# A change to a kernel

A Trainium2 kernel in raw Bass. Each change is traced through the code before it is run; then its result is given, and at the end why.

## The inputs

The reference program's inputs, by name, type and shape:

~~~text
L0_attn_x: float32 [16, 256, 128]
L0_attn_w_norm: float32 [128]
L0_attn_W_in: float32 [128, 384]
L0_attn_lambda_log: float32 [128]
L0_attn_W_out: float32 [128, 128]
L0_ffn_weight: float32 [128, 128]
L0_ffn_disha: float32 [64, 128]
L1_attn_time_mix_k: float32 [128]
L1_attn_time_mix_v: float32 [128]
L1_attn_time_mix_r: float32 [128]
L1_attn_time_decay: float32 [128]
L1_attn_time_first: float32 [128]
L1_attn_Wk: float32 [128, 128]
L1_attn_Wv: float32 [128, 128]
L1_attn_Wr: float32 [128, 128]
L1_attn_Wo: float32 [128, 128]
L1_attn_ln_w: float32 [128]
L1_attn_ln_b: float32 [128]
L1_ffn_ln1_w: float32 [128]
L1_ffn_ln1_b: float32 [128]
L1_ffn_ln2_w: float32 [128]
L1_ffn_ln2_b: float32 [128]
L1_ffn_conv_w: float32 [128, 1, 3]
L1_ffn_attn_w: float32 [128, 384]
L1_ffn_proj_w: float32 [128, 128]
L1_ffn_router_w: float32 [128, 4]
L1_ffn_expert_wv: float32 [4, 128, 1024]
L1_ffn_expert_proj: float32 [4, 512, 128]
~~~

## The kernel

This version passes the check below. Parts that the changes do not touch are left out, as marked.

~~~python
from contextlib import ExitStack
import concourse.bass as bass
from concourse import mybir
# ... lines 4 to 9 stand in the diff
ds = bass.ds
P = 128
B, T, C = 16, 256, 128
TOK = B * T
NT = TOK // P
CH = 512
NCH = TOK // CH
TPC = CH // P
SPC = CH // T
# ... lines 19 to 24 stand in the diff
K_PART = (0, 1, 2, 0, 1, 0)
MAX_ROW = 96
LANES = 4
PARAMS = ["w_norm", "lambda_log", "mix_k", "mix_v", "mix_r", "decay", "first", "ln_w", "ln_b",
          "ln1_w", "ln1_b", "ln2_w", "ln2_b", "conv0", "conv1", "conv2"]
GROUPS = ((0, 0, 4), (0, 4, 4), (1, 0, 8), (0, 8, 4), (0, 12, 4), (1, 8, 8))
NG = len(GROUPS)
NS = 12
class Signal:
    def __init__(self, sem, per=1):
        self.sem, self.per = sem, per
    def start(self, eng):
        eng.sem_inc(self.sem, 2 * self.per)
    def done(self, c, n=None):
        return (c + 2) * self.per + (self.per if n is None else n)
    def freed(self, c):
        return (c + 1) * self.per
class Fixed:
    def __init__(self, sem):
        self.sem = sem
class Lanes:
    def __init__(self, sems, per):
        self.sems, self.per = sems, per
    def start(self, eng):
        for s in self.sems:
            eng.sem_inc(s, self.per)
    def wait_done(self, eng, u, turn):
        eng.wait_ge(self.sems[u], (turn + 2) * self.per)
    def wait_freed(self, eng, u, turn):
        eng.wait_ge(self.sems[u], (turn + 1) * self.per)
def run_steps(eng, n, step, lag, period=2):
    lo = (lag + period - 1) // period * period
    hi = lo + (n - lo) // period * period
    def fixed(s):
        step(s, lambda l: (s - l, (s - l) % period, (s - l) // period), lambda l: 0 <= s - l < n)
    for s in range(lo):
        fixed(s)
    if hi > lo:
        with eng.Fori(0, (hi - lo) // period) as i:
            for w in range(lo, lo + period):
                step(i * period + w,
                     lambda l: (i * period + (w - l), (w - l) % period, i + (w - l) // period),
# ... lines 67 to 75 stand in the diff
                part(c, c % 2, c // 2)
def in_turn(eng, n, parts, period=2):
    def step(s, at, live):
        for lag, part in parts:
            if live(lag):
# ... lines 81 to 90 stand in the diff
        def sem(name):
            return ctx.enter_context(nc.semaphore(name))
        def signal(name, per=1):
            return Signal(sem(name), per)
        X = sb("X", [P, NT, C])
        XRES = sb("XRES", [P, NT, C])
        Y = sb("Y", [P, NT, C])
        V = sb("V", [P, NT, C])
        XA = V
        bn = sb("bn", [P, NT, 6])
        mean, var, half = (sb(k, [P, NT]) for k in ("mean", "var", "half"))
# ... lines 102 to 113 left out
        W_proj = sb("W_proj", [P, C])
        W_router = sb("W_router", [P, E])
        ident = sb("ident", [P, P])
        ident_b = sb("ident_b", [P, P], BF16)
        rope = sb("rope", [P, 2, T])
        masks = sb("masks", [P, 2, P])
        masks_b = sb("masks_b", [P, 2, 4, P], BF16)
        pick = sb("pick", [P, E])
# ... lines 122 to 125 left out
        ones = sb("ones", [P, T])
        xs = sb("xs", [P, 2, TPC, C])
        xT = sb("xT", [P, 2, CH])
        ta, tr, gv, ga, rv, uu, y = (sb(k, [P, 2, CH]) for k in ("ta", "tr", "gv", "ga", "rv", "uu", "y"))
# ... lines 130 to 132 left out
        hc = ga
        rot = mix
        full, rem = rv, uu
        kq = Y[:].rearrange("p n c -> p (n c)").bitcast(BF16)[:, 0:2 * 2 * 3 * CH].rearrange(
# ... lines 137 to 144 stand in the diff
        Pt = mix[:].rearrange("p u n t -> p (u n t)")[:, 0:2048].rearrange("p (u n) -> p u n", u=2)
        M = sb("M", [P, 2, 2, H])
        mp = hp[:].rearrange("p u s t -> p (u s t)").bitcast(BF16)[0:H, 0:LANES * 2 * T].rearrange(
# ... lines 148 to 163 stand in the diff
        prep_act = sem("prep_act")
        prep_pool = sem("prep_pool")
        N_POOL = 7
        stat_v = sem("stat_v")
        s_xs = signal("s_xs")
        s_new = signal("s_new")
        s_res = signal("s_res")
        s_tr = signal("s_tr")
        s_xT = signal("s_xT")
        s_out = signal("s_out")
        s_mmA = signal("s_mmA", 3)
        s_actA = signal("s_actA", 5)
# ... lines 176 to 180 left out
        s_mmC = signal("s_mmC", 3)
        s_sig = signal("s_sig")
        s_kvC = signal("s_kvC", 4)
        s_conv = signal("s_conv", 3)
        s_mmD = signal("s_mmD", 5)
        s_rot = signal("s_rot", 4)
        s_full = signal("s_full", 2)
        s_hi = signal("s_hi", 4)
        s_lo = signal("s_lo", 4)
        s_v = signal("s_v")
        s_st = Lanes([sem(f"s_st{u}") for u in range(2)], 32)
        s_ldst = Lanes([sem(f"s_ldst{u}") for u in range(LANES)], 16 * 12)
        s_mrow = Lanes([sem(f"s_mrow{u}") for u in range(LANES)], 32)
        s_use = signal("s_use")
        s_S = signal("s_S", NS)
        s_max = signal("s_max", NS)
        s_mT = signal("s_mT")
        s_mp = signal("s_mp", 2)
        s_ST = signal("s_ST", NG)
        s_exp = signal("s_exp", NG)
        s_pv = signal("s_pv", NG)
        s_yr = signal("s_yr", 2)
        s_yT = signal("s_yT", 2)
# ... lines 204 to 229 stand in the diff
                  .then_inc(ld_x[c], 16)
            def store_parts(c, u, turn):
                for n in range(2):
# ... lines 233 to 238 stand in the diff
                           max(s_ST.per * (b - LANES + 3), 1))
                for n, (dst, split) in enumerate(((QS, Q_PART), (KS, K_PART))):
                    for k, part in enumerate(split):
                        sp.dma_start(
                            dst[D * k:D * (k + 1), u, :, :],
                            qk_dram[n, part, :, ds(b * T, T)].rearrange("(h d) t -> d h t", d=D),
                        ).then_inc(s_ldst.sems[u], 16)
            def max_rows(b, u, turn):
                sp.wait_ge(s_mp.sem, s_mp.done(b))
                for r in range(2):
                    sp.dma_start(QS[MAX_ROW + r:MAX_ROW + r + 1, u, :, :], mp[:, u, r, :])\
                      .then_inc(s_mrow.sems[u], 16)
# ... lines 251 to 264 stand in the diff
            for s in (s_rv, s_dif, s_vx, s_full, s_sum):
                s.start(pool)
            fills = ((ones[:], 1.0), (hp[:], 0.0), (stack_q[:], 0.0), (stack_k[:], 0.0), (Vx[:], 0.0),
                     (KS[MAX_ROW:MAX_ROW + 2, :, :, :], 1.0), (Vx[:, :, :, :, D:D + 1], 1.0))
            for n, (to, value) in enumerate(fills):
                if n:
                    pool.wait_ge(prep_pool, n)
                pool.memset(to, value).then_inc(prep_pool, 1)
            def gates(c, u, turn):
                pool.wait_ge(s_actA.sem, s_actA.done(c, 5))
                pool.wait_ge(s_uu.sem, s_uu.freed(c))
                pool.tensor_tensor(rv[:, u, :], tr[:, u, :], gv[:, u, :], ALU.mult).then_inc(s_rv.sem, 1)
            def shift(c, u, turn):
                pool.wait_ge(s_xT.sem, s_xT.done(TR0["C"] + c))
# ... lines 279 to 288 left out
            def spread_values(b, u, turn):
                pool.wait_ge(s_pv.sem, s_pv.freed(b))
                for kb in range(2):
                    ins = pool.tensor_copy(
                        Vx[:, u % 2, kb, :, 0:D],
                        V[:, ds(b * 2 + kb, 1), :].rearrange("p o (h d) -> p (o h) d", h=H))
                ins.then_inc(s_vx.sem, 1)
            pool.wait_ge(s_v.sem, s_v.done(NCH - 1))
            in_turn(pool, B, [(0, spread_values)])
            def add_streams(c, u, turn):
# ... lines 299 to 314 stand in the diff
            nc.scalar.activation(lam[:, 0:1], par("lambda_log"), ACT.Tanh, scale=0.5).then_inc(prep_act, 1)
            nc.scalar.activation(dec[:, 0:1], par("decay"), ACT.Tanh, scale=0.5).then_inc(prep_act, 1)
            def copy_turned(stage, users):
                def part(c, u, turn):
                    act.wait_ge(s_tr.sem, s_tr.done(TR0[stage] + c))
                    for sig, value in users:
                        act.wait_ge(sig.sem, value(c))
                    nc.scalar.copy(xT[:, u, :], ps[:, 0, :]).then_inc(s_xT.sem, 1)
                return part
            def scale_turned(stage, dst, w, b, users):
                def part(c, u, turn):
                    act.wait_ge(s_tr.sem, s_tr.done(TR0[stage] + c))
                    for sig, value in users:
                        act.wait_ge(sig.sem, value(c))
                    src, to = ps[:, 0, :], dst[:, u]
                    if dst is hp:
                        src, to = src.rearrange("p (s t) -> p s t", s=SPC), hp[:, u, :, 2:T + 2]
                    nc.scalar.activation(to, src, ACT.Identity, bias=par(b), scale=par(w)).then_inc(s_xT.sem, 1)
                return part
# ... lines 334 to 364 left out
            def attend(s, at, live):
# ... lines 366 to 368 left out
                for g in range(NG):
                    act.wait_ge(s_ST.sem, s_ST.done(b, g + 1))
                    act.wait_ge(s_pv.sem, s_pv.done(b, g - 1))
                    nc.scalar.activation(Pt[:, g % 2, :].rearrange("p (k n) -> p k n", k=2),
                                         ps[:, 2 + 2 * (g % 2):4 + 2 * (g % 2), :], ACT.Exp,
                                         scale=SCALE).then_inc(s_exp.sem, 1)
                    if g in (3, 5):
                        half = 0 if g == 3 else 1
                        act.wait_ge(s_pv.sem, s_pv.done(b, 3 * half + 3))
                        act.wait_ge(s_yT.sem, s_yT.done(b, half - 1))
# ... lines 379 to 399 stand in the diff
            def take_stats(src, c):
                for j in range(TPC):
                    dve.bn_stats(bn[:, tiles(c, j), :].rearrange("p o s -> p (o s)"),
                                 src[:, tiles(c, j), :].rearrange("p o c -> p (o c)"))
            links = [0]
            def link(*made):
                links[0] += 1
                made[-1].then_inc(stat_v, 1)
                dve.wait_ge(stat_v, links[0])
            def factors(stage, part):
# ... lines 410 to 431 left out
                    link(dve.scalar_tensor_tensor(out=r, in0=w, scalar=1.5, in1=r, op0=ALU.add, op1=ALU.mult))
                if stage in "AC":
                    link(dve.tensor_scalar(rp1[:, t], r1[:, t], 1.0, None, ALU.add),
                         dve.tensor_tensor(mr[:, t], mean[:, t], r1[:, t], ALU.mult))
# ... lines 436 to 445 stand in the diff
                        return
                    for j in range(TPC):
                        x = source[stage][:, tiles(c, j), :].rearrange("p o c -> p (o c)")
                        to = XRES[:, tiles(c, j), :].rearrange("p o c -> p (o c)")
                        if stage == "D":
                            ins = dve.tensor_scalar(to, x, mean[:, tiles(c, j)], r1[:, tiles(c, j)],
                                                    ALU.subtract, ALU.mult)
                        else:
                            ins = dve.tensor_scalar(to, x, rp1[:, tiles(c, j)], mr[:, tiles(c, j)],
                                                    ALU.mult, ALU.subtract)
                    ins.then_inc(s_res.sem, 1)
                return part
            def add_product(stage):
                k0 = NEW0[stage]
                to = XA if stage == "F" else X
                def part(c, u, turn):
                    dve.wait_ge(s_out.sem, s_out.done(k0 + c))
                    kept = X if stage == "B" else XRES
                    if stage != "B":
                        dve.wait_ge(s_res.sem, s_res.done(RES0[stage] + c))
                    dve.tensor_tensor(to[:, ds(c * TPC, TPC), :], ps[:, 7, :].rearrange("p (t c) -> p t c", t=TPC),
# ... lines 467 to 474 stand in the diff
                take_stats(X, c)
                if (c + 1) % (NCH // 2) == 0:
                    factors("A", c // (NCH // 2))
            dve.wait_ge(ld_w, 16 * N_W)
            dve.wait_ge(prep_act, 3)
            dve.wait_ge(prep_pool, 1)
            dve.tensor_scalar(W_in[:], W_in[:], par("w_norm"), None, ALU.mult).then_inc(prep, 1)
            dve.tensor_scalar(lam[:, 1:2], lam[:, 0:1], -0.5, -0.5, ALU.mult, ALU.add).then_inc(prep, 1)
            dve.tensor_scalar(dec[:, 1:2], dec[:, 0:1], 0.5, 0.5, ALU.mult, ALU.add).then_inc(prep, 1)
            dve.wait_ge(prep, 3)
            dve.tensor_scalar(W_out[:], W_out[:], lam[:, 1:2], None, ALU.mult).then_inc(prep, 1)
# ... lines 486 to 494 left out
                dve.wait_ge(s_out.sem, s_out.freed(NEW0["A"] + c))
# ... lines 496 to 521 left out
                dve.wait_ge(s_out.sem, s_out.freed(NEW0["C"] + c))
                dve.tensor_tensor(y[:, u, :], sk[:, u, :], rg[:, u, :], ALU.mult).then_inc(s_kvC.sem, 1)
            def convolve(c, u, turn):
                dve.wait_ge(s_xT.sem, s_xT.done(TR0["D"] + c))
# ... lines 526 to 541 left out
            def low_parts(c, u, turn):
                s_st.wait_freed(dve, u, turn)
                for n in range(2):
                    dve.wait_ge(s_hi.sem, s_hi.done(c, 2 * n + 1))
                    dve.tensor_tensor(rem[:, n, :], full[:, n, :], kq[:, u, n, 0, :], ALU.subtract)\
                        .then_inc(s_lo.sem, 1)
                    dve.wait_ge(s_hi.sem, s_hi.done(c, 2 * n + 2))
                    dve.tensor_tensor(kq[:, u, n, 2, :], rem[:, n, :], kq[:, u, n, 1, :], ALU.subtract)\
                        .then_inc(s_lo.sem, 1)
            dense([("A", 0, scale_inputs("A")), ("A", 2, recur), ("A", 3, add_product("A")),
                   ("B", 0, scale_inputs("B")), ("B", 1, add_product("B")),
                   ("C", 0, scale_inputs("C")), ("C", 1, mixes), ("C", 2, states), ("C", 3, add_product("C")),
                   ("D", 0, scale_inputs("D")), ("D", 1, convolve), ("D", 2, rotations), ("D", 2, low_parts)])
# ... lines 555 to 560 stand in the diff
                    dve.wait_ge(s_mT.sem, s_mT.freed(b))
                if n < 4:
                    to, src = M[:, u, 0, 4 * n:4 * n + 4], ps[:, n % 2, :].rearrange("p (h k) -> p h k", h=4)
                else:
                    h = 2 * (n - 4)
                    to, src = M[:, u, 1, h:h + 2], ps[:, n % 2, :].rearrange("p (h k) -> p h k", h=2)
                dve.tensor_reduce(to, src, AX_X, ALU.max).then_inc(s_max.sem, 1)
            def normalise(b, half):
                u = half
                dve.wait_ge(s_yT.sem, s_yT.done(b, half + 1))
# ... lines 571 to 580 left out
            def minus_max(b, u, turn):
# ... lines 582 to 585 left out
                dve.scalar_tensor_tensor(out=mp[:, u, 1, :], in0=ps[0:H, 7, 0:T], scalar=-1.0,
                                         in1=mp[:, u, 0, :], op0=ALU.mult, op1=ALU.subtract)\
                    .then_inc(s_mp.sem, 1)
            def attend(s, at, live):
                for n in range(NS):
                    if live(0):
                        b, u, _ = at(0)
                        maximum(b, u % 2, n)
                    if n == 2 and live(2):
                        normalise(at(2)[0], 1)
                if live(1):
                    normalise(at(1)[0], 0)
# ... lines 598 to 658 stand in the diff
                k0 = NEW0[stage]
                def part(c, u, turn_):
                    ready(c)
                    pe.wait_ge(s_new.sem, s_new.done(k0 + c - 1))
                    for j in range(TPC):
                        ins = pe.matmul(ps[:, 7, j * C:(j + 1) * C], a[:, u, j * P:(j + 1) * P], w[:],
                                        start=(j == 0), stop=True, skip_group_check=True)
                    ins.then_inc(s_out.sem, 1)
                return part
            pe.wait_ge(ld_w, 16 * N_W)
            pe.wait_ge(prep, 7)
            def project_a(c, u, turn_):
                pe.wait_ge(s_xT.sem, s_xT.done(TR0["A"] + c))
# ... lines 672 to 682 left out
            def project_d(c, u, turn_):
# ... lines 684 to 689 left out
                for j in range(TPC):
                    ins = pe.matmul(ps[:, 5, j * C:(j + 1) * C], hc[:, u, j * P:(j + 1) * P], W_v[:],
                                    start=(j == 0), stop=True, skip_group_check=True)
                ins.then_inc(s_mmD.sem, 1)
            def weights_there(c, u, turn_):
                if c == 0:
                    pe.wait_ge(ld_w2, 16 * N_W2)
            dense([("A", 0, turn("A")), ("A", 1, project_a),
                   ("A", 3, product("A", y, W_out, lambda c: pe.wait_ge(s_y.sem, s_y.done(c)))),
                   ("B", 0, turn("B")),
                   ("B", 1, product("B", xT, W_ffn, lambda c: pe.wait_ge(s_xT.sem, s_xT.done(TR0["B"] + c)))),
# ... lines 701 to 707 stand in the diff
                if n < 4:
                    pe.matmul(bank, ident_b[:], masks_b[:, 0].rearrange("p k c -> p (k c)"), start=True, stop=False,
                              skip_group_check=True)
                    for k in range(4):
                        ins = pe.matmul(bank[:, k * P:(k + 1) * P], QS[0:MAX_ROW, lane, 4 * n + k, 0:P],
                                        KS[0:MAX_ROW, lane, 4 * n + k, 0:P], start=False, stop=True,
                                        skip_group_check=True)
# ... lines 715 to 759 left out
            def attend(s, at, live):
# ... lines 761 to 765 left out
                for g in range(NG):
# ... lines 767 to 773 left out
                    if live(1):
# ... lines 775 to 779 left out
                        if g == 4:
                            pe.wait_ge(s_mp.sem, s_mp.done(b1))
                            turn_outputs(b1, 0)
                    if g == 4 and live(0):
                        b0, lane0, _ = at(0)
                        pe.wait_ge(s_max.sem, s_max.done(b0))
                        if live(1):
                            pe.wait_ge(s_yn.sem, s_yn.done(b1, 1))
                        for q in range(2):
                            ins = pe.transpose(ps[0:H, 7, q * P:(q + 1) * P], M[:, lane0 % 2, q, :], ident[:])
                        ins.then_inc(s_mT.sem, 1)
# ... lines 791 to 830 stand in the diff
    import concourse.bacc as bacc
    from concourse.bass_utils import run_bass_kernel_spmd as run
    g = {k: np.asarray(v) for k, v in inputs.items()}
    L1 = "L1_attn_"
    F = "L1_ffn_"
# ... lines 836 to 841 left out
    freq = (1.0 / np.float32(10000.0) ** (np.arange(0, D, 2, dtype=np.float32) / np.float32(D))).astype(np.float32)
    angle = np.arange(T, dtype=np.float32)[:, None] * freq[None, :]
    angle = np.concatenate([angle, angle], 1).T
# ... lines 845 to 850 stand in the diff
        "params": np.stack(columns, 1),
        "w_in": g["L0_attn_W_in"], "w_out": g["L0_attn_W_out"], "w_ffn": g["L0_ffn_weight"].T,
# ... lines 853 to 862 stand in the diff
    for name, a in arrays.items():
        a = np.ascontiguousarray(a)
        data[f"in_{name}"] = a
# ... lines 866 to 870 left out
~~~

## The check

Each version is built for the chip and then run in the instruction-level simulator with its race detector on. The run must end, and the outputs must be finite and agree with the reference within bounds. A version can fail by a data race, a semaphore race, a deadlock, NaN or inf, wrong values, a read of memory that it has not written, or a refusal by the build. The simulator fills memory that was never written with NaN and refuses most reads of bytes that still belong to an earlier tile.

## Change 1, to the kernel above

~~~diff
--- before.py
+++ after.py
@@ -4,6 +4,7 @@
 F32 = mybir.dt.float32
 BF16 = mybir.dt.bfloat16
 I32 = mybir.dt.int32
+U32 = mybir.dt.uint32
 ALU = mybir.AluOpType
 ACT = mybir.ActivationFunctionType
 AX_X = mybir.AxisListType.X
@@ -19,6 +20,10 @@
 H, D = 16, 8
 E, FF = 4, 512
 FB = FF // P
+GROUPS_G = 2
+GT = NT // GROUPS_G
+GB = GT + E - 1
+NB = GROUPS_G * GB
 LN_EPS, RMS_EPS = 1e-5, 1e-6
 SCALE = float(D) ** -0.5
 Q_PART = (0, 0, 0, 1, 1, 2)
@@ -67,9 +72,9 @@
                      lambda l: True)
     for s in range(hi, n + lag):
         fixed(s)
-START = {"A": 0, "B": NCH + 2, "C": 2 * NCH + 2, "D": 3 * NCH + 4}
+START = {"A": 0, "B": NCH + 2, "C": 2 * NCH + 2, "D": 3 * NCH + 4, "F": 0, "G": NCH // GROUPS_G + 1}
 def dense(parts):
-    for s in range(START["D"] + NCH + 2):
+    for s in range(START["D"] + NCH + 3):
         for stage, lag, part in parts:
             c = s - START[stage] - lag
             if 0 <= c < NCH:
@@ -81,10 +86,12 @@
                 part(*at(lag))
     run_steps(eng, n, step, max(lag for lag, _ in parts), period)
 def model_kernel(nc, x_in, params_in, w_in, w_out, w_ffn, disha2, w_kvr, w_o, w_qk, w_v, w_proj,
-                 w_router, w_up, w_down, ident_in, rope_in, mask_in, pick_in, out):
+                 w_router, w_up, w_down, ident_in, rope_in, mask_in, pick_in, before_in, block_in, out):
     x_tiles = x_in.rearrange("(n p) c -> p n c", p=P)
     out_tiles = out.rearrange("(n p) c -> p n c", p=P)
     qk_dram = nc.dram_tensor("qk_parts", [2, 3, P, TOK], BF16, kind="Internal").ap()
+    sorted_in = nc.dram_tensor("sorted_in", [NB * P, C], F32, kind="Internal").ap()
+    sorted_out = nc.dram_tensor("sorted_out", [NB * P, C], F32, kind="Internal").ap()
     with ExitStack() as ctx:
         def sb(name, shape, dt=F32):
             return ctx.enter_context(nc.sbuf_tensor(name, shape, dt))
@@ -137,8 +144,8 @@
             "p (u n a t) -> p u n a t", u=2, n=2, a=3)
         stack_q = sb("stack_q", [P, LANES * H * T // 2])
         QS = stack_q[:].bitcast(BF16).rearrange("p (l h t) -> p l h t", l=LANES, h=H)
-        W_up = stack_q[:, 0:E * 2 * FF].rearrange("p (e f) -> p e f", e=E)
-        W_down = stack_q[:, E * 2 * FF:E * 3 * FF].rearrange("p (e f c) -> p e f c", e=E, f=FB)
+        W_up = stack_q[:, 0:E * 2 * FF]
+        W_down = stack_q[:, E * 2 * FF:E * 3 * FF]
         stack_k = sb("stack_k", [P, LANES * H * T // 2])
         KS = stack_k[:].bitcast(BF16).rearrange("p (l h t) -> p l h t", l=LANES, h=H)
         Vx = sb("Vx", [P, 2, 2, H, 32])
@@ -148,16 +155,41 @@
             "h (l r t) -> h l r t", l=LANES, r=2)
         yr = xs[:].rearrange("p u t c -> p u (t c)")
         rden = sb("rden", [P, 2, 2, 2, 4])
-        lmax, smax = (sb(k, [P, TPC]) for k in ("lmax", "smax"))
-        eq, pk, oh = (sb(k, [P, TPC, E]) for k in ("eq", "pk", "oh"))
-        sg, glu = ta, tr
+        HN = Y
+        used = [0]
+        def late(*shape):
+            n = 1
+            for k in shape:
+                n *= k
+            a = stack_k[:, used[0]:used[0] + n]
+            used[0] += n
+            if len(shape) == 1:
+                return a
+            names = "abc"[:len(shape)]
+            return a.rearrange(f"p ({' '.join(names)}) -> p {' '.join(names)}",
+                               **{k: v for k, v in zip(names, shape)})
+        hs = late(LANES, C)
+        hT, yo = late(2, C), late(2, C)
+        xTg, sg, glu, gT = ta, tr, gv, ga
+        before = sb("before", [P, P])
+        before_b, ones_b = (sb(k, [P, P], BF16) for k in ("before_b", "ones_b"))
+        block_at = sb("block_at", [P, NB])
+        logits, pk, oh, at4 = (late(NT, E) for _ in range(4))
+        oh_b = late(NT * E // 2).bitcast(BF16).rearrange("p (t e) -> p t e", e=E)
+        lmax, smax, posf = (late(NT) for _ in range(3))
+        pos = late(NT).bitcast(U32)
+        cum = late(E, GT)
+        padded_i = late(E).bitcast(I32)
+        padded, ends, starts = (late(E) for _ in range(3))
+        expf = late(NB)
+        exp_i = late(NB).bitcast(I32)
         ps = ctx.enter_context(nc.psum_tensor("ps", [P, 8, 512], F32))
         def par(name):
             k = PARAMS.index(name)
             return params[:, k:k + 1]
         ld_x = [sem(f"ld_x{c}") for c in range(NCH)]
         ld_w = sem("ld_w")
-        N_W, N_W2 = 6, 9
+        N_W, N_W2 = 6, 11
         ld_w2 = sem("ld_w2")
         ld_e = sem("ld_e")
         prep = sem("prep")
@@ -204,26 +236,31 @@
         s_rden = signal("s_rden", 2)
         s_yn = signal("s_yn", 2)
         s_vx = signal("s_vx")
-        s_yc = signal("s_yc")
         s_sum = signal("s_sum")
-        s_rt = signal("s_rt")
-        s_oh = signal("s_oh", 5)
-        s_up = signal("s_up", 2 * E * FB)
-        s_silu = signal("s_silu", E * FB)
-        s_glu = signal("s_glu", E * FB)
-        s_dn = signal("s_dn", E * FB)
-        s_acc = signal("s_acc", E)
+        zeroed = sem("zeroed")
+        s_turnG, s_xTG, s_rt, s_lg = (signal(k) for k in ("s_turnG", "s_xTG", "s_rt", "s_lg"))
+        s_cnt = sem("s_cnt")
+        route_v = sem("route_v")
+        scattered = [sem(f"scattered{g}") for g in range(GROUPS_G)]
+        gathered = [sem(f"gathered{c}") for c in range(NCH)]
+        s_hs = Lanes([sem(f"s_hs{u}") for u in range(LANES)], 16)
+        s_yo = Lanes([sem(f"s_yo{u}") for u in range(2)], 16)
+        s_bT, s_hT, s_up, s_silu, s_glu, s_gT, s_gTc, s_dn, s_yc = (
+            signal(k) for k in ("s_bT", "s_hT", "s_up", "s_silu", "s_glu", "s_gT", "s_gTc", "s_dn", "s_yc"))
+        s_fin = sem("s_fin")
         stored = sem("stored")
         XS0 = {k: NCH * n for n, k in enumerate("ABCDG")}
-        TR0 = {k: NCH * n for n, k in enumerate("ABCDFG")}
+        TR0 = {k: NCH * n for n, k in enumerate("ABCDF")}
         RES0 = {k: NCH * n for n, k in enumerate("ACF")}
         NEW0 = {k: NCH * n for n, k in enumerate("ABCF")}
         TWICE = "ACD"
         source = {"A": X, "B": X, "C": X, "D": X, "G": XA}
+        ONE_HOT = [6 + g * (17 + E) for g in range(GROUPS_G)]
+        ROUTED = [17 + g * (17 + E) for g in range(GROUPS_G)]
         block = ctx.enter_context(nc.Block())
         @block.sync
         def _(sp):
-            for s in (s_st, s_ldst, s_mrow):
+            for s in (s_st, s_ldst, s_mrow, s_hs, s_yo):
                 s.start(sp)
             for c in range(NCH):
                 sp.dma_start(X[:, c * TPC:(c + 1) * TPC, :], x_tiles[:, c * TPC:(c + 1) * TPC, :])\
@@ -233,6 +270,8 @@
                     sp.wait_ge(s_lo.sem, s_lo.done(c, 2 * n + 2))
                     sp.dma_start(qk_dram[n, :, :, ds(c * CH, CH)].rearrange("a p t -> p a t"),
                                  kq[:, u, n, :, :]).then_inc(s_st.sems[u], 16)
+            sp.wait_ge(prep_pool, 4)
+            sp.dma_start(sorted_in.rearrange("(p n) c -> p (n c)", p=P), stack_q[:, 0:NB * C]).then_inc(zeroed, 16)
             dense([("D", 2, store_parts)])
             def load_stack(b, u, turn):
                 sp.wait_ge(s_ST.sem, s_ST.per * (b - LANES + 3) if not isinstance(b, int) else
@@ -251,14 +290,29 @@
             for u in range(2):
                 s_st.wait_done(sp, u, NCH // 2 - 1)
             sp.wait_ge(prep_pool, N_POOL)
+            sp.wait_ge(zeroed, 16)
             in_turn(sp, B, [(0, load_stack), (2, max_rows)], LANES)
             sp.wait_ge(s_ST.sem, s_ST.done(B - 1))
             sp.dma_start(W_up, w_up).then_inc(ld_e, 16)
             sp.dma_start(W_down, w_down).then_inc(ld_e, 16)
-            def store_out(c, u, turn):
-                sp.wait_ge(s_acc.sem, s_acc.done(c))
-                sp.dma_start(out_tiles[:, ds(c * TPC, TPC), :], XRES[:, ds(c * TPC, TPC), :]).then_inc(stored, 16)
-            in_turn(sp, NCH, [(0, store_out)])
+            def load_block(k, u, turn):
+                sp.wait_ge(s_bT.sem, s_bT.done(k - LANES) if not isinstance(k, int) else max(k - LANES + 3, 1))
+                sp.dma_start(hs[:, u, :], sorted_in[ds(k * P, P), :]).then_inc(s_hs.sems[u], 16)
+            def store_block(k, u, turn):
+                sp.wait_ge(s_yc.sem, s_yc.done(k))
+                sp.dma_start(sorted_out[ds(k * P, P), :], yo[:, u % 2, :]).then_inc(s_yo.sems[u % 2], 16)
+            def blocks(s, at, live):
+                if live(0):
+                    load_block(*at(0))
+                if live(3):
+                    store_block(*at(3))
+            for g in range(GROUPS_G):
+                sp.wait_ge(scattered[g], 16 * GT)
+            run_steps(sp, NB, blocks, 3, LANES)
+            for c in range(NCH):
+                sp.wait_ge(s_fin, c + 1)
+                sp.dma_start(out_tiles[:, c * TPC:(c + 1) * TPC, :], XRES[:, c * TPC:(c + 1) * TPC, :])\
+                  .then_inc(stored, 16)
             sp.wait_ge(stored, 16 * NCH)
         @block.gpsimd
         def _(pool):
@@ -299,16 +353,34 @@
                 pool.wait_ge(s_new.sem, s_new.done(NEW0["F"] + c))
                 pool.tensor_tensor(XRES[:, ds(c * TPC, TPC), :], X[:, ds(c * TPC, TPC), :],
                                    XA[:, ds(c * TPC, TPC), :], ALU.add).then_inc(s_sum.sem, 1)
-            in_turn(pool, NCH, [(0, add_streams)])
+            dense([("F", 1, add_streams)])
+            for g in range(GROUPS_G):
+                if g == 0:
+                    pool.wait_ge(zeroed, 16)
+                pool.wait_ge(route_v, ROUTED[g])
+                for t in range(g * GT, (g + 1) * GT):
+                    pool.indirect_dma_start(
+                        out=sorted_in, out_offset=bass.IndirectOffsetOnAxis(ap=pos[:, t:t + 1], axis=0),
+                        in_=HN[:, t, :], in_offset=None).then_inc(scattered[g], 16)
+            for g in range(GROUPS_G):
+                for u in range(2):
+                    k = (g + 1) * GB
+                    pool.wait_ge(s_yo.sems[u], 16 * (1 + (k + 1 - u) // 2))
+                for t in range(g * GT, (g + 1) * GT):
+                    pool.indirect_dma_start(
+                        out=X[:, t, :], out_offset=None, in_=sorted_out,
+                        in_offset=bass.IndirectOffsetOnAxis(ap=pos[:, t:t + 1], axis=0))\
+                        .then_inc(gathered[t // TPC], 16)
         @block.scalar
         def _(act):
-            for s in (s_xT, s_actA, s_sig, s_hi, s_v, s_exp, s_yr, s_yc, s_silu):
+            for s in (s_xT, s_actA, s_sig, s_hi, s_v, s_exp, s_yr, s_xTG, s_lg, s_hT, s_silu, s_gTc):
                 s.start(act)
             for n, (dst, src) in enumerate((
                     (params[:], params_in), (W_in[:], w_in), (ident[:], ident_in), (W_out[:], w_out),
                     (W_ffn[:], w_ffn), (DISHA[:], disha2), (W_kvr[:], w_kvr), (W_o[:], w_o),
                     (W_qk[:], w_qk), (W_v[:], w_v), (W_proj[:], w_proj), (W_router[:], w_router),
-                    (rope[:], rope_in), (masks[:], mask_in), (pick[:], pick_in))):
+                    (rope[:], rope_in), (masks[:], mask_in), (pick[:], pick_in),
+                    (before[:], before_in), (block_at[:], block_in))):
                 act.dma_start(dst, src).then_inc(ld_w if n < N_W else ld_w2, 16)
             act.wait_ge(ld_w, 16 * N_W)
             nc.scalar.activation(first[:], par("first"), ACT.Exp).then_inc(prep_act, 1)
@@ -379,21 +451,34 @@
                         nc.scalar.copy(yr[:, half, :], ps[:, 6, :]).then_inc(s_yr.sem, 1)
             run_steps(act, B, attend, 1)
             out_f = lambda c: s_out.freed(NEW0["F"] + c)
-            def take_outputs(c, u, turn):
-                act.wait_ge(s_tr.sem, s_tr.freed(TR0["F"] + c))
-                nc.scalar.copy(xs[:, u], Y[:, ds(c * TPC, TPC), :]).then_inc(s_yc.sem, 1)
-            act.wait_ge(s_yn.sem, s_yn.done(B - 1))
-            in_turn(act, NCH, [(0, take_outputs), (1, copy_turned("F", [(s_out, out_f)]))])
-            def act_g(c, u, turn):
-                for n in range(E * FB):
-                    act.wait_ge(s_up.sem, s_up.done(c, 2 * n + 1))
-                    act.wait_ge(s_glu.sem, s_glu.done(c, n - 1))
-                    nc.scalar.activation(sg[:, n % 2, :], ps[:, 2 + n % 2, :], ACT.Silu).then_inc(s_silu.sem, 1)
-            in_turn(act, NCH, [(0, scale_turned("G", xT, "ln2_w", "ln2_b", [(s_up, s_up.freed)])), (1, act_g)])
+            def scale_g(c, u, turn):
+                act.wait_ge(s_turnG.sem, s_turnG.done(c))
+                act.wait_ge(s_rt.sem, s_rt.freed(c))
+                nc.scalar.activation(xTg[:, u, :], ps[:, 1, :], ACT.Identity, bias=par("ln2_b"),
+                                     scale=par("ln2_w")).then_inc(s_xTG.sem, 1)
+            def take_logits(c, u, turn):
+                act.wait_ge(s_rt.sem, s_rt.done(c))
+                nc.scalar.copy(logits[:, c * TPC:(c + 1) * TPC, :],
+                               ps[:, 2 + u, 0:TPC * E].rearrange("p (t e) -> p t e", t=TPC)).then_inc(s_lg.sem, 1)
+            dense([("F", 0, copy_turned("F", [(s_out, out_f)])), ("G", 0, scale_g), ("G", 1, take_logits)])
+            def block_in_(k, u, turn):
+                act.wait_ge(s_bT.sem, s_bT.done(k))
+                act.wait_ge(s_up.sem, s_up.freed(k))
+                nc.scalar.activation(hT[:, u, :], ps[:, 0, 0:P], ACT.Identity, bias=par("ln2_b"),
+                                     scale=par("ln2_w")).then_inc(s_hT.sem, 1)
+            def block_silu(k, u, turn):
+                act.wait_ge(s_up.sem, s_up.done(k))
+                act.wait_ge(s_glu.sem, s_glu.freed(k))
+                nc.scalar.activation(sg[:, u, :], ps[:, 1 + u, :], ACT.Silu).then_inc(s_silu.sem, 1)
+            def block_turned(k, u, turn):
+                act.wait_ge(s_gT.sem, s_gT.done(k))
+                act.wait_ge(s_dn.sem, s_dn.freed(k))
+                nc.scalar.copy(gT[:, u, :], ps[:, 5, :]).then_inc(s_gTc.sem, 1)
+            in_turn(act, NB, [(2, block_turned), (0, block_in_), (1, block_silu)])
         @block.vector
         def _(dve):
             for s in (s_xs, s_new, s_res, s_uu, s_y, s_mix, s_kvC, s_conv, s_rot, s_lo, s_max,
-                      s_mp, s_rden, s_yn, s_oh, s_glu, s_acc):
+                      s_mp, s_rden, s_yn, s_glu, s_yc):
                 s.start(dve)
             def tiles(c, j):
                 return ds(c * TPC + j, 1)
@@ -436,10 +521,12 @@
             def scale_inputs(stage):
                 f = rs if stage in TWICE else r1
                 def part(c, u, turn):
-                    dve.wait_ge(s_tr.sem, s_tr.freed(TR0[stage] + c))
+                    if stage != "G":
+                        dve.wait_ge(s_tr.sem, s_tr.freed(TR0[stage] + c))
                     for j in range(TPC):
                         x = source[stage][:, tiles(c, j), :].rearrange("p o c -> p (o c)")
-                        ins = dve.tensor_scalar(xs[:, u, j, :], x, mean[:, tiles(c, j)],
+                        to = HN[:, c * TPC + j, :] if stage == "G" else xs[:, u, j, :]
+                        ins = dve.tensor_scalar(to, x, mean[:, tiles(c, j)],
                                                 f[:, tiles(c, j)], ALU.subtract, ALU.mult)
                     ins.then_inc(s_xs.sem, 1)
                     if stage in "BG":
@@ -467,8 +554,8 @@
                                       kept[:, ds(c * TPC, TPC), :], ALU.add).then_inc(s_new.sem, 1)
                     dve.drain()
                     take_stats(to, c)
-                    if stage != "F" and (c + 1) % (NCH // 2) == 0:
-                        factors("ABCD"["ABCD".index(stage) + 1], c // (NCH // 2))
+                    if (c + 1) % (NCH // 2) == 0:
+                        factors({"A": "B", "B": "C", "C": "D", "F": "G"}[stage], c // (NCH // 2))
                 return part
             for c in range(NCH):
                 dve.wait_ge(ld_x[c], 16)
@@ -555,6 +642,8 @@
             dve.wait_ge(ld_w2, 16 * N_W2)
             for k in range(4):
                 dve.tensor_copy(masks_b[:, :, k, :], masks[:]).then_inc(prep, 1)
+            dve.tensor_copy(before_b[:], before[:]).then_inc(prep, 1)
+            dve.tensor_copy(ones_b[:], ones[:, 0:P]).then_inc(prep, 1)
             def maximum(b, u, n):
                 dve.wait_ge(s_S.sem, s_S.done(b, n + 1))
                 if n == 0:
@@ -598,61 +687,82 @@
                 if live(0):
                     minus_max(*at(0))
             run_steps(dve, B, attend, 2, LANES)
-            in_turn(dve, NCH, [(0, add_product("F"))])
-            def choose(c, u, turn):
-                dve.wait_ge(s_rt.sem, s_rt.done(c))
-                dve.wait_ge(s_acc.sem, s_acc.done(c - 1))
-                lg = ps[:, 1, 0:TPC * E].rearrange("p (t e) -> p t e", t=TPC)
-                dve.tensor_reduce(lmax[:], lg, AX_X, ALU.max).then_inc(s_oh.sem, 1)
-                dve.wait_ge(s_oh.sem, s_oh.done(c, 1))
-                wide = lambda a: a[:].rearrange("p (t e) -> p t e", e=1).to_broadcast([P, TPC, E])
-                dve.tensor_tensor(eq[:], lg, wide(lmax), ALU.is_equal).then_inc(s_oh.sem, 1)
-                dve.wait_ge(s_oh.sem, s_oh.done(c, 2))
-                dve.tensor_tensor(pk[:], eq[:], pick[:].rearrange("p (t e) -> p t e", t=1).to_broadcast([P, TPC, E]),
-                                  ALU.mult).then_inc(s_oh.sem, 1)
-                dve.wait_ge(s_oh.sem, s_oh.done(c, 3))
-                dve.tensor_reduce(smax[:], pk[:], AX_X, ALU.max).then_inc(s_oh.sem, 1)
-                dve.wait_ge(s_oh.sem, s_oh.done(c, 4))
-                dve.tensor_tensor(oh[:], pk[:], wide(smax), ALU.is_equal).then_inc(s_oh.sem, 1)
-                dve.wait_ge(s_oh.sem, s_oh.done(c, 5))
-            def gate(c, n):
-                dve.wait_ge(s_silu.sem, s_silu.done(c, n + 1))
-                dve.wait_ge(s_up.sem, s_up.done(c, 2 * n + 2))
-                dve.wait_ge(s_dn.sem, s_dn.done(c, n - 1))
-                dve.tensor_tensor(glu[:, n % 2, :], sg[:, n % 2, :], ps[:, 4 + n % 2, :], ALU.mult)\
-                    .then_inc(s_glu.sem, 1)
-            def accumulate(c, e):
-                dve.wait_ge(s_dn.sem, s_dn.done(c, FB * (e + 1)))
-                dve.wait_ge(s_acc.sem, s_acc.done(c, e))
-                for j in range(TPC):
-                    to = XRES[:, tiles(c, j), :].rearrange("p o c -> p (o c)")
-                    ins = dve.scalar_tensor_tensor(out=to, in0=ps[:, 6 + e % 2, j * C:(j + 1) * C],
-                                                   scalar=oh[:, j, e:e + 1], in1=to, op0=ALU.mult, op1=ALU.add)
-                ins.then_inc(s_acc.sem, 1)
-            def experts(c, u, turn):
-                choose(c, u, turn)
-                for n in range(E * FB):
-                    gate(c, n)
-                    if n % FB == 1 and n > FB:
-                        accumulate(c, n // FB - 1)
-                accumulate(c, E - 1)
-            for part in range(2):
-                factors("G", part)
-            dve.wait_ge(s_sum.sem, s_sum.done(NCH - 1))
-            in_turn(dve, NCH, [(0, scale_inputs("G")), (1, experts)])
+            def route(c, u, turn):
+                if (c + 1) % (NCH // GROUPS_G):
+                    return
+                g = c // (NCH // GROUPS_G)
+                t = slice(g * GT, (g + 1) * GT)
+                k = slice(g * GB, (g + 1) * GB)
+                wide = lambda a: a.rearrange("p (t e) -> p t e", e=1).to_broadcast([P, GT, E])
+                over = lambda a: a.rearrange("p (t e) -> p t e", t=1).to_broadcast([P, GT, E])
+                def link(*made):
+                    routes[0] += 1
+                    made[-1].then_inc(route_v, 1)
+                    dve.wait_ge(route_v, routes[0])
+                dve.wait_ge(s_lg.sem, s_lg.done(c))
+                link(dve.tensor_reduce(lmax[:, t], logits[:, t, :], AX_X, ALU.max))
+                link(dve.tensor_tensor(pk[:, t, :], logits[:, t, :], wide(lmax[:, t]), ALU.is_equal))
+                link(dve.tensor_tensor(pk[:, t, :], pk[:, t, :], over(pick[:]), ALU.mult))
+                link(dve.tensor_reduce(smax[:, t], pk[:, t, :], AX_X, ALU.max))
+                link(dve.tensor_tensor(oh[:, t, :], pk[:, t, :], wide(smax[:, t]), ALU.is_equal))
+                link(dve.tensor_copy(oh_b[:, t, :], oh[:, t, :]))
+                assert routes[0] == ONE_HOT[g]
+                dve.wait_ge(s_cnt, g + 1)
+                tile_n = ps[:, 5, 0:GT * E].rearrange("p (t e) -> p t e", t=GT)
+                link(*(dve.tensor_tensor_scan(cum[:, e, :], ones[:, 0:GT], tile_n[:, :, e], 0.0, ALU.mult, ALU.add)
+                       for e in range(E)))
+                link(dve.tensor_scalar(padded_i, cum[:, :, GT - 1], float(P - 1), None, ALU.add))
+                shift = P.bit_length() - 1
+                link(dve.tensor_scalar(padded_i, padded_i, shift, shift, ALU.logical_shift_right,
+                                       ALU.logical_shift_left))
+                link(dve.tensor_copy(padded, padded_i))
+                link(dve.tensor_tensor_scan(ends, ones[:, 0:E], padded, float(g * GB * P), ALU.mult, ALU.add))
+                link(dve.tensor_tensor(starts, ends, padded, ALU.subtract),
+                     dve.tensor_tensor(at4[:, t, :], cum[:].rearrange("p e t -> p t e"), tile_n, ALU.subtract))
+                link(dve.tensor_tensor(at4[:, t, :], at4[:, t, :],
+                                       ps[:, 4, 0:GT * E].rearrange("p (t e) -> p t e", t=GT), ALU.add))
+                link(dve.tensor_tensor(at4[:, t, :], at4[:, t, :], over(starts), ALU.add))
+                link(dve.tensor_tensor(at4[:, t, :], at4[:, t, :], oh[:, t, :], ALU.mult))
+                link(dve.tensor_reduce(posf[:, t], at4[:, t, :], AX_X, ALU.add))
+                link(dve.tensor_copy(pos[:, t], posf[:, t]))
+                assert routes[0] == ROUTED[g]
+                link(dve.tensor_scalar(expf[:, k], block_at[:, k], starts[:, 1:2], None, ALU.is_ge))
+                for e in range(2, E):
+                    link(dve.scalar_tensor_tensor(out=expf[:, k], in0=block_at[:, k], scalar=starts[:, e:e + 1],
+                                                  in1=expf[:, k], op0=ALU.is_ge, op1=ALU.add))
+                link(dve.tensor_scalar(exp_i[:, k], expf[:, k], float(FF), None, ALU.mult))
+            routes = [0]
+            dense([("F", 1, add_product("F")), ("G", 0, scale_inputs("G")), ("G", 2, route)])
+            def block_glu(k, u, turn):
+                dve.wait_ge(s_silu.sem, s_silu.done(k))
+                dve.wait_ge(s_gT.sem, s_gT.freed(k))
+                dve.tensor_tensor(glu[:, u, :], sg[:, u, :], ps[:, 3 + u, :], ALU.mult).then_inc(s_glu.sem, 1)
+            def block_out(k, u, turn):
+                dve.wait_ge(s_dn.sem, s_dn.done(k))
+                s_yo.wait_freed(dve, u, turn)
+                dve.tensor_copy(yo[:, u, :], ps[:, 6 + u, 0:C]).then_inc(s_yc.sem, 1)
+            in_turn(dve, NB, [(1, block_glu), (2, block_out)])
+            for c in range(NCH):
+                dve.wait_ge(gathered[c], 16 * TPC)
+                t = slice(c * TPC, (c + 1) * TPC)
+                if c == 0:
+                    dve.wait_ge(s_sum.sem, s_sum.done(NCH - 1))
+                dve.tensor_tensor(XRES[:, t, :], XRES[:, t, :], X[:, t, :], ALU.add).then_inc(s_fin, 1)
         @block.tensor
         def _(pe):
-            for s in (s_tr, s_out, s_mmA, s_mmC, s_mmD, s_S, s_mT, s_ST, s_pv, s_yT, s_rt, s_up, s_dn):
+            for s in (s_tr, s_out, s_mmA, s_mmC, s_mmD, s_S, s_mT, s_ST, s_pv, s_yT, s_turnG, s_rt, s_bT, s_up,
+                      s_gT, s_dn):
                 s.start(pe)
             def turn(stage):
                 def part(c, u, turn_):
                     pe.wait_ge(s_xT.sem, s_xT.done(TR0[stage] + c - 1))
                     if stage == "F":
-                        pe.wait_ge(s_yc.sem, s_yc.done(c))
+                        pe.wait_ge(s_yn.sem, s_yn.done(B - 1))
                     else:
                         pe.wait_ge(s_xs.sem, s_xs.done(XS0[stage] + c))
                     for j in range(TPC):
-                        ins = pe.transpose(ps[:, 0, j * P:(j + 1) * P], xs[:, u, j, :], ident[:])
+                        src = Y[:, c * TPC + j, :] if stage == "F" else xs[:, u, j, :]
+                        ins = pe.transpose(ps[:, 0, j * P:(j + 1) * P], src, ident[:])
                     ins.then_inc(s_tr.sem, 1)
                 return part
             def product(stage, a, w, ready):
@@ -701,7 +811,7 @@
                    ("C", 0, weights_there), ("C", 0, turn("C")), ("C", 1, project_c),
                    ("C", 3, product("C", y, W_o, lambda c: pe.wait_ge(s_kvC.sem, s_kvC.done(c)))),
                    ("D", 0, turn("D")), ("D", 1, project_d)])
-            pe.wait_ge(prep, 11)
+            pe.wait_ge(prep, 13)
             def scores(b, lane, n):
                 pe.wait_ge(s_max.sem, s_max.done(b, n - 1))
                 bank = ps[:, n % 2, :]
@@ -791,40 +901,68 @@
                 if live(1):
                     weigh(b1, lane1 % 2, NG - 1)
             run_steps(pe, B, attend, 2, LANES)
-            in_turn(pe, NCH, [(0, turn("F")), (1, product(
-                "F", xT, W_proj, lambda c: pe.wait_ge(s_xT.sem, s_xT.done(TR0["F"] + c))))])
-            def route(c, u):
-                pe.wait_ge(s_xT.sem, s_xT.done(TR0["G"] + c))
-                pe.wait_ge(s_oh.sem, s_oh.done(c - 1))
+            def turn_g(c, u, turn_):
+                pe.wait_ge(s_xTG.sem, s_xTG.done(c - 1))
+                pe.wait_ge(s_xs.sem, s_xs.done(XS0["G"] + c))
                 for j in range(TPC):
-                    ins = pe.matmul(ps[:, 1, j * E:(j + 1) * E], xT[:, u, j * P:(j + 1) * P], W_router[:],
+                    ins = pe.transpose(ps[:, 1, j * P:(j + 1) * P], HN[:, c * TPC + j, :], ident[:])
+                ins.then_inc(s_turnG.sem, 1)
+            def logits_g(c, u, turn_):
+                pe.wait_ge(s_xTG.sem, s_xTG.done(c))
+                pe.wait_ge(s_lg.sem, s_lg.freed(c))
+                for j in range(TPC):
+                    ins = pe.matmul(ps[:, 2 + u, j * E:(j + 1) * E], xTg[:, u, j * P:(j + 1) * P], W_router[:],
                                     start=(j == 0), stop=True, skip_group_check=True)
                 ins.then_inc(s_rt.sem, 1)
-            def up(c, u, n):
-                e, f = n // FB, n % FB
-                pe.wait_ge(s_glu.sem, s_glu.done(c, n - 1))
-                for k in range(2):
-                    pe.matmul(ps[:, 2 + 2 * k + n % 2, :], W_up[:, e, k * FF + f * P:k * FF + (f + 1) * P],
-                              xT[:, u, :], start=True, stop=True).then_inc(s_up.sem, 1)
-            def down(c, u, n):
-                e, f = n // FB, n % FB
-                pe.wait_ge(s_glu.sem, s_glu.done(c, n + 1))
-                if f == 0:
-                    pe.wait_ge(s_acc.sem, s_acc.done(c, e - 1))
-                for j in range(TPC):
-                    ins = pe.matmul(ps[:, 6 + e % 2, j * C:(j + 1) * C], glu[:, n % 2, j * P:(j + 1) * P],
-                                    W_down[:, e, f, :], start=(f == 0 and j == 0), stop=(f == FB - 1),
-                                    skip_group_check=True)
+            def count_g(c, u, turn_):
+                if (c + 1) % (NCH // GROUPS_G):
+                    return
+                g = c // (NCH // GROUPS_G)
+                pe.wait_ge(route_v, ONE_HOT[g])
+                o = oh_b[:, g * GT:(g + 1) * GT, :].rearrange("p t e -> p (t e)")
+                pe.matmul(ps[:, 4, 0:GT * E], before_b[:], o, start=True, stop=True)
+                pe.matmul(ps[:, 5, 0:GT * E], ones_b[:], o, start=True, stop=True).then_inc(s_cnt, 1)
+            dense([("F", 0, turn("F")),
+                   ("F", 1, product("F", xT, W_proj, lambda c: pe.wait_ge(s_xT.sem, s_xT.done(TR0["F"] + c)))),
+                   ("G", 0, turn_g), ("G", 1, logits_g), ("G", 2, count_g)])
+            pe.wait_ge(ld_e, 32)
+            pe.wait_ge(route_v, ROUTED[-1] + E)
+            def block_turn(k, u, turn_):
+                s_hs.wait_done(pe, u, turn_)
+                pe.wait_ge(s_hT.sem, s_hT.done(k - 1))
+                pe.transpose(ps[:, 0, 0:P], hs[:, u, :], ident[:]).then_inc(s_bT.sem, 1)
+            def block_up(k, u, turn_, e):
+                pe.wait_ge(s_hT.sem, s_hT.done(k))
+                pe.wait_ge(s_glu.sem, s_glu.freed(k))
+                for n in range(2):
+                    ins = pe.matmul(ps[:, 1 + 2 * n + u % 2, :], hT[:, u % 2, :], W_up[:, ds(e * 2 + n * FF, FF)],
+                                    start=True, stop=True)
+                ins.then_inc(s_up.sem, 1)
+            def block_back(k, u, turn_):
+                pe.wait_ge(s_glu.sem, s_glu.done(k))
+                pe.wait_ge(s_gTc.sem, s_gTc.done(k - 1))
+                for f in range(FB):
+                    ins = pe.transpose(ps[:, 5, f * P:(f + 1) * P], glu[:, u % 2, f * P:(f + 1) * P], ident[:])
+                ins.then_inc(s_gT.sem, 1)
+            def block_down(k, u, turn_, e):
+                pe.wait_ge(s_gTc.sem, s_gTc.done(k))
+                pe.wait_ge(s_yc.sem, s_yc.freed(k))
+                for f in range(FB):
+                    ins = pe.matmul(ps[:, 6 + u % 2, 0:C], gT[:, u % 2, f * P:(f + 1) * P],
+                                    W_down[:, ds(e + f * C, C)], start=(f == 0), stop=(f == FB - 1))
                 ins.then_inc(s_dn.sem, 1)
-            def experts(c, u, turn_):
-                route(c, u)
-                up(c, u, 0)
-                for n in range(1, E * FB):
-                    up(c, u, n)
-                    down(c, u, n - 1)
-                down(c, u, E * FB - 1)
-            pe.wait_ge(ld_e, 32)
-            in_turn(pe, NCH, [(0, turn("G")), (1, experts)])
+            def blocks(s, at, live):
+                def expert(l):
+                    return pe.value_load(exp_i[0:1, ds(at(l)[0], 1)], min_val=0, max_val=(E - 1) * FF)
+                if live(2):
+                    block_back(*at(2))
+                if live(0):
+                    block_turn(*at(0))
+                if live(1):
+                    block_up(*at(1), expert(1))
+                if live(2):
+                    block_down(*at(2), expert(2))
+            run_steps(pe, NB, blocks, 2, LANES)
 _OUTS = [((B, T, C), "float32")]
 def kernel(**inputs):
     import numpy as np
@@ -845,6 +983,7 @@
     sign = np.where(np.arange(D) < D // 2, -1.0, 1.0)[:, None]
     rope = np.stack([np.tile(np.cos(angle), (H, 1)), np.tile(np.sin(angle) * sign, (H, 1))], 1).astype(np.float32)
     q, k = np.arange(P)[:, None], np.arange(P)[None, :]
+    before = (q < k).astype(np.float32)
     mask = np.stack([np.where(k > q, -1e30, 0.0), np.where(q > k, -1e30, 0.0)], 1).astype(np.float32)
     arrays = {
         "x": g["L0_attn_x"].reshape(TOK, C),
@@ -853,10 +992,11 @@
         "disha2": np.concatenate([g["L0_ffn_disha"], g["L0_ffn_disha"]], 0),
         "w_kvr": np.concatenate([g[L1 + "Wk"].T, g[L1 + "Wv"].T, g[L1 + "Wr"].T], 1), "w_o": g[L1 + "Wo"].T,
         "w_qk": np.concatenate([wq, wq[:, turned], wk, wk[:, turned]], 1), "w_v": wv, "w_proj": g[F + "proj_w"],
-        "w_router": g[F + "router_w"], "w_up": g[F + "expert_wv"].transpose(1, 0, 2),
-        "w_down": g[F + "expert_proj"].reshape(E, FB, P, C).transpose(2, 0, 1, 3),
+        "w_router": g[F + "router_w"], "w_up": g[F + "expert_wv"].transpose(1, 0, 2).reshape(C, E * 2 * FF),
+        "w_down": g[F + "expert_proj"].reshape(E, FB, P, C).transpose(2, 0, 1, 3).reshape(P, E * FF),
         "ident": np.eye(P, dtype=np.float32), "rope": rope, "mask": mask,
         "pick": np.tile(np.arange(E, 0, -1, dtype=np.float32), (P, 1)),
+        "before": before, "block": np.tile(np.arange(NB, dtype=np.float32) * P, (P, 1)),
     }
     nc = bacc.Bacc("TRN2", target_bir_lowering=False, num_devices=1)
     data, args = {}, []
~~~

### Trace

1. Hunks in order.
- Constants: GT=16, GB=19, NB=38. START gains F=0 and G=5; the dense range becomes 39.
- Two DRAM buffers (`sorted_in`, `sorted_out`). W_up and W_down become flat views of stack_q. Late buffers are carved from stack_k. HN=Y; ta, tr, gv, ga are reused. New `before`, `before_b`, `ones_b`, `block_at`. N_W2=11.
- New semaphores; ONE_HOT and ROUTED counts.
- sync: zero DMA, block loads and stores, final stores. gpsimd: scatter and gather. scalar: scale, logits, block parts. vector: HN, `route`, glu, out, final add. tensor: router, counts, dynamic expert matmuls.
- Host: `before`, `block`, flattened weights.

2. Do the load counts and names agree? The scalar list now has 17 entries; 6 count on ld_w and 11 on ld_w2, matching `N_W, N_W2 = 6, 11`. The argument order ends pick, before, block, out, as does the array order. `prep` was 11 and two copies are added, so `pe.wait_ge(prep, 13)` is right. `ones` was awaited by `dve.wait_ge(prep_pool, 1)`.

3. Zeroing. `sp.wait_ge(prep_pool, 4)` follows the memsets of ones, hp, stack_q and stack_k. Columns read: 38·128=4864 of 8192. The first load into QS stands behind `sp.wait_ge(zeroed, 16)`, so the DMA source is not overwritten. The scatter also waits on zeroed. All 4864 rows are finite.

4. Late buffers. The sum is 512+256+256+512+64+96+32+64+4+12+38+38=1884 columns, inside 8192. The first write is `logits`, behind `s_rt.done`, which PE raises after every attention matmul; the Trainium skill (the TensorE page) has matmuls complete in program order, so KS is no longer read. New separate tensors add about 1 KiB, less the removed ones.

5. F and G pipeline. DVE at s does add F(s-1), scale G(s-5), route(s-7). `factors("G",0)` runs at s=4 and G starts at s=5; `factors("G",1)` runs at s=8 and c=4 starts at s=9. HN[c] overwrites Y[c] only after add F(c), whose s_out follows turn F(c). PE turn F waits `s_yn.done(B-1)` = 36 = 4+32, so all Y exists.

6. Route counting. For g=0: six links to oh_b (ONE_HOT 6). Then scan 7, add 8, shift 9, copy 10, ends 11, starts/at4 12, three at4 ops 15, reduce 16, pos 17 = ROUTED[0]. Then expf 18, 19, 20 and exp_i 21. For g=1: 27 and 38, and the end is 42 = `ROUTED[-1] + E`. PE count at s=10 waits for 6; DVE gets there after s_lg(3), which scalar makes at s=9. No cycle.

7. Values. `before[q,k]=q<k` as lhsT gives the earlier tokens of the tile; ones_b gives tile totals. The inclusive scan minus tile_n is exclusive, and starts carry 2432 for g=1. The padded total is at most (2048+508)//128=19 blocks, so GB suffices. The shift by 7 and back rounds to 128. The Vector pages give an immediate as a raw pattern in bit mode; the builder's encoding of integer 7 is not visible, and nothing printed contradicts it. Positions below 4864 are exact in fp32. Each scan or at4 operation has only one PSUM input.

8. Expert offsets. exp_i=512e. W_up starts at 1024e+512n, maximum end 3072+512+512=4096. W_down starts at 512e+128f, maximum end 2048. Both match the host layouts. PE waits 42 on route_v before the first `value_load`, and ld_e=32 for the weights.

9. Block slots. Load k waits k-1 on s_bT, which is 2+(k-3), so turn k-4 has read hs[u]. sync has lo=4, hi=36, then 36..40; k=37 waits 36. s_hs lane turn 0 waits 32 = start 16 + one DMA. For yo, block k waits for store k-2: turn 1 needs 32. One DMA is in flight per semaphore.

10. Block deadlock. PE step s: back(s-2), turn(s), up(s-1), down(s-2). Back needs glu(s-2), from up at step s-1. Scalar at s: turned(s-2), in(s), silu(s-1); its first needs back, which PE does first. Down(s-2) needs gTc(s-2), then available. sync store(s-3) needs down at PE step s-1, which needs load s-1, already issued. The last step drains likewise.

11. Banks at the transition. Bank 0: product F(7) awaited s_xT. Bank 1: logits(7) awaited s_xTG. Banks 2 and 3: DVE awaited s_lg(7) before 42. Banks 4 and 5: 42 follows their reads. Bank 7: add F precedes route on DVE. Bank 6: normalise followed yr. In the loop, glu(k-2) frees 1+u and 3+u, hT(k-1) frees 0, gTc(k-1) frees 5, yc(k-2) frees 6+u. Every reuse has a wait.

12. Scatter and gather. `scattered[g]` reaches 16·16=256. Gather 0 waits yo: u=0 16·11 (ten even blocks), u=1 16·10 (nine odd). Gather 1: 16·20 each. `gathered[c]` reaches 64. Does group 0's gather overlap later stores? Its indices stay below 2432 and later blocks start there. Scatter rows are unique.

13. Does the gather into X collide with `add_streams`, which reads X on gpsimd? The printed chain to the gather has no s_sum wait; only DVE waits it, later. The Trainium skill's GPSIMD page says a next Pool instruction may start while other cores are finishing theirs. Program order puts two scatter groups and the wait for 19 stored blocks between, but this is not a completion edge. This is the weakest point. XRES itself is closed by `dve.wait_ge(s_sum.sem, s_sum.done(NCH - 1))`.

14. Weighing. Counts, slots, banks and values close. The riskiest new access is the gather's write of X; program order on gpsimd and the yo waits `16 * (1 + (k + 1 - u) // 2)` put it far behind the read, though no semaphore does so strictly. A second exposure is a detector that takes the indirect access as the whole DRAM buffer. Either would be a data race; no certain fault was found, so a pass is forecast.

Verdict before the run: it passes the check (chance of passing: 64 in 100).

### Result

The version failed with a data race.

~~~text
RaceCondition: Single-core race (core 0)
WRITE(X) without proper synchronization with prior op READ(X) which is Pool instruction #77, but this WRITE is only synchronized with Pool instructions through #76. The current op is SDMA packets on SWDGE queue 0 (qPoolDynamic) engines 0,1,2,3,4,5,6,7,8,9,10,11,12,13,14,15 (#32 on engine 0).
Prior Instruction I-681 :  PL TensorTensor wait:S[s_new]>=27 out=[dt.float32@XRES_set:[[4096, 128], [1, 512]]] in=[dt.float32@X_set:[[4096, 128], [1, 512]], dt.float32@V_set:[[4096, 128], [1, 512]]] op=AluOpType.add  update:S[s_sum]++1
Current Instruction I-799 :  PL DMACopy out=[dt.float32@X_set:[[4096, 128], [1, 128]]] in=[dt.float32@sorted_out_set:[[128, 4864], [1, 128]], dt.uint32@stack_k_set+1696:[[8192, 128], [1, 1]], R[Pool_last_index_797]] queue=qPoolDynamic mode=Copy oob_is_err=True cce_op=AluOpType.bypass single_packet=False ant_dge_precooked=False  update:S[gathered0]+=16
~~~

## Trying a fix

Step 13 found it. The gather into `X` with `S[gathered0]+=16` meets the unfinished `add_streams` read, Pool instruction #77, whose `S[s_new]>=27` is c = 0. A repair can make Pool wait for all eight `s_sum` increments before its first gather; the wait on the Vector engine comes too late.

~~~diff
--- before.py
+++ after.py
@@ -363,4 +363,5 @@
                         out=sorted_in, out_offset=bass.IndirectOffsetOnAxis(ap=pos[:, t:t + 1], axis=0),
                         in_=HN[:, t, :], in_offset=None).then_inc(scattered[g], 16)
+            pool.wait_ge(s_sum.sem, s_sum.done(NCH - 1))
             for g in range(GROUPS_G):
                 for u in range(2):
~~~

`s_sum.done(NCH - 1)` is 10: two from the start and one from each of eight additions, all issued earlier on Pool, so the wait ends and covers every gather's tile of `X`. It adds no deadlock. The scatters ran without a report, which suggests that indirect rows are tracked well enough. Later blocks, overlap of `sorted_out` stores with the first gathers, and the final values remain untested and carry the risk. Chance of passing: 78 in 100.

The patched version passed the check.

The pass confirms that the one wait removes the race, and that no second fault stood behind it in this check; the patched version was not run on a chip. It cures the fault and keeps the change whole. "before its first gather" asks more than the hazard does: that gather writes tile 0, so `s_sum.done(0)` would cover it, and each later chunk needs its own add. The patch gives up that finer order. No other printed place needs mending.

## Why change 1 failed

The deciding rule is in the message, and the Trainium skill's GPSIMD page agrees: consecutive Pool instructions are no barrier between Q7 cores, and an instruction's completion gates whatever waits on its semaphore, not the next Pool instruction. Whether a chip would be harmed is unclear: the scatters and the wait for 19 stored blocks lie between the pair (not run). In the original kernel the add stood too, but no printed later line wrote X.

The trace in hindsight. Step 13 named the exact pair and said that program order "is not a completion edge". Step 14 then discounted it: program order and the yo waits "put it far behind the read, though no semaphore does so strictly". It assumed that distance in time would satisfy the detector. The missing edge is independent of schedule, so the fault could be called certain from the code. The printed code showed this: the `s_yo` chain runs through routing, expert blocks and stores, and nobody on it waits on `s_sum`; DVE's wait on it was moved from before `scale_inputs("G")` to after `gathered[c]`.

Step 14's second exposure, an indirect access taken as the whole DRAM buffer, did not come true: the patched version still gathers group 0 from the one `sorted_out` that later blocks are stored to, and it passed. The recounted waits of steps 9 and 12 hold.

To carry over. When a gpsimd DMA overwrites bytes that an earlier gpsimd compute instruction reads or writes, or reads bytes that it writes, find on the path to the DMA an explicit gpsimd drain, or a wait that shows this instruction complete: on its own semaphore, or on that of a later gpsimd compute instruction whose completion implies it. Program order and long unrelated waits in between do not replace it, and a wait placed after the DMA's completion comes too late.
